# Count-window one-hots built per pair of windows in fp16: interleaved key buffer, replicated key iota held in agg, smaller out-of-window marker, b_mm/b_oh protocol per pair

A Trainium2 kernel in raw Bass, reviewed for correctness before it was run.

## The reference

~~~python
import numpy as np
import jax
import jax.numpy as jnp
def _softmax(x, axis=-1):
    return jax.nn.softmax(x, axis=axis)
def _gelu(x):
    return jax.nn.gelu(x, approximate=True)
def _silu(x):
    return jax.nn.silu(x)
def _sigmoid(x):
    return jax.nn.sigmoid(x)
def _layernorm(x, axis=-1, eps=1e-05):
    m = jnp.mean(x, axis=axis, keepdims=True)
    v = jnp.var(x, axis=axis, keepdims=True)
    return (x - m) / jnp.sqrt(v + eps)
def _scatter_add(tgt, idx, src, axis=0):
    return tgt.at[idx].add(src)
def _segment_sum(src, seg, n):
    return jax.ops.segment_sum(src, seg, n)
kernel_name = 'mk_gnn_resnorm_d4_gnn_r32_14f152'
def setup_inputs(seed: int=0):
    np.random.seed(seed)
    _w = jnp.asarray
    def _rec_inputs():
        import jax
        import jax.numpy as jnp
        _gk = jax.random.key(seed)
        x = -0.0001006 + 1 * jax.random.normal(jax.random.fold_in(_gk, 1), (3125, 96), jnp.float32)
        _s = jax.random.randint(jax.random.fold_in(_gk, 2), (50000,), 0, 3125, jnp.int32)
        _d = jax.random.randint(jax.random.fold_in(_gk, 3), (50000,), 0, 3125, jnp.int32)
        _loop = jnp.arange(3125, dtype=jnp.int32)
        src = jnp.concatenate([_s, _d, _loop])
        dst = jnp.concatenate([_d, _s, _loop])
        _o = jnp.argsort(dst, stable=True)
        src = src[_o]
        dst = dst[_o]
        edge_attr_96 = 5.93493e-05 + 1.00006 * jax.random.normal(jax.random.fold_in(_gk, 12), (103125, 96), jnp.float32)
        return (x, src, dst, edge_attr_96)
    x, src, dst, edge_attr_96 = _rec_inputs()
    def _L0_gnn_setup():
        import jax, jax.numpy as jnp
        import numpy as np
        N_NODES = 50000
        N_EDGES = 25000
        D = 96
        key = jax.random.key(seed)
        k_x, k_src, k_dst, k_ws, k_wn = jax.random.split(key, 5)
        x = jax.random.normal(k_x, (N_NODES, D), dtype=jnp.float32)
        src = jax.random.randint(k_src, (N_EDGES,), 0, N_NODES, dtype=jnp.int32)
        dst = jax.random.randint(k_dst, (N_EDGES,), 0, N_NODES, dtype=jnp.int32)
        W_self = jax.random.normal(k_ws, (D, D), dtype=jnp.float32) / np.sqrt(D)
        W_neigh = jax.random.normal(k_wn, (D, D), dtype=jnp.float32) / np.sqrt(D)
        b = jnp.zeros((D,), dtype=jnp.float32)
        return {'x': x, 'src': src, 'dst': dst, 'W_self': W_self, 'W_neigh': W_neigh, 'b': b}
    _L0_gnn_all = _L0_gnn_setup()
    _L0_gnn_in = {k: v for k, v in _L0_gnn_all.items() if k in ('W_self', 'W_neigh', 'b')}
    del _L0_gnn_all
    def _L1_gnn_setup():
        import jax, jax.numpy as jnp
        import numpy as np
        N_NODES = 50000
        N_EDGES = 25000
        IN_DIM = 96
        NUM_HEADS = 8
        HEAD_DIM = IN_DIM // NUM_HEADS
        key = jax.random.key(seed)
        ks = jax.random.split(key, 11)
        s = 1.0 / np.sqrt(IN_DIM)
        return {'x': jax.random.normal(ks[0], (N_NODES, IN_DIM), dtype=jnp.float32), 'edge_index': jax.random.randint(ks[1], (2, N_EDGES), 0, N_NODES, dtype=jnp.int64), 'edge_attr': jax.random.normal(ks[2], (N_EDGES, IN_DIM), dtype=jnp.float32), 'Wq': jax.random.normal(ks[3], (IN_DIM, IN_DIM), dtype=jnp.float32) * s, 'bq': jax.random.normal(ks[4], (IN_DIM,), dtype=jnp.float32) * s, 'Wk': jax.random.normal(ks[5], (IN_DIM, IN_DIM), dtype=jnp.float32) * s, 'bk': jax.random.normal(ks[6], (IN_DIM,), dtype=jnp.float32) * s, 'We': jax.random.normal(ks[7], (IN_DIM, IN_DIM), dtype=jnp.float32) * s, 'be': jax.random.normal(ks[8], (IN_DIM,), dtype=jnp.float32) * s, 'Wv': jax.random.normal(ks[9], (IN_DIM, IN_DIM), dtype=jnp.float32) * s, 'bv': jax.random.normal(ks[10], (IN_DIM,), dtype=jnp.float32) * s}
    _L1_gnn_all = _L1_gnn_setup()
    _L1_gnn_in = {k: v for k, v in _L1_gnn_all.items() if k in ('Wq', 'bq', 'Wk', 'bk', 'We', 'be', 'Wv', 'bv')}
    del _L1_gnn_all
    def _L2_gnn_setup():
        import jax, jax.numpy as jnp
        import numpy as np
        N_NODES = 50000
        N_EDGES = 25000
        IN_FEATS = 96
        OUT_FEATS = 96
        key = jax.random.key(seed)
        k1, k2, k3, k4, k5 = jax.random.split(key, 5)
        feat = jax.random.normal(k1, (N_NODES, IN_FEATS), dtype=jnp.float32)
        weight = jax.random.normal(k2, (IN_FEATS, OUT_FEATS), dtype=jnp.float32) * 0.05
        bias = jax.random.normal(k3, (OUT_FEATS,), dtype=jnp.float32) * 0.05
        src = jax.random.randint(k4, (N_EDGES,), 0, N_NODES, dtype=jnp.int64 if jax.config.jax_enable_x64 else jnp.int32)
        dst = jax.random.randint(k5, (N_EDGES,), 0, N_NODES, dtype=jnp.int64 if jax.config.jax_enable_x64 else jnp.int32)
        return {'feat': feat, 'weight': weight, 'bias': bias, 'src': src, 'dst': dst}
    _L2_gnn_all = _L2_gnn_setup()
    _L2_gnn_in = {k: v for k, v in _L2_gnn_all.items() if k in ('weight', 'bias')}
    del _L2_gnn_all
    def _L3_gnn_setup():
        import jax, jax.numpy as jnp
        import numpy as np
        N_NODES = 50000
        N_EDGES = 25000
        D_IN = 96
        D_OUT = 96
        key = jax.random.key(seed)
        k1, k2, k3, k4, k5, k6 = jax.random.split(key, 6)
        x = jax.random.normal(k1, (N_NODES, D_IN), dtype=jnp.float32)
        edge_index = jax.random.randint(k2, (2, N_EDGES), 0, N_NODES, dtype=jnp.int32)
        W_lin = jax.random.normal(k3, (D_OUT, D_IN), dtype=jnp.float32) * 0.1
        b_lin = jax.random.normal(k4, (D_OUT,), dtype=jnp.float32) * 0.1
        W_root = jax.random.normal(k5, (D_OUT, D_IN), dtype=jnp.float32) * 0.1
        b_root = jax.random.normal(k6, (D_OUT,), dtype=jnp.float32) * 0.1
        return {'x': x, 'edge_index': edge_index, 'W_lin': W_lin, 'b_lin': b_lin, 'W_root': W_root, 'b_root': b_root}
    _L3_gnn_all = _L3_gnn_setup()
    _L3_gnn_in = {k: v for k, v in _L3_gnn_all.items() if k in ('W_lin', 'b_lin', 'W_root', 'b_root')}
    del _L3_gnn_all
    return {'x': x, 'src': src, 'dst': dst, 'edge_attr_96': edge_attr_96, 'L0_gnn_W_self': _L0_gnn_in['W_self'], 'L0_gnn_W_neigh': _L0_gnn_in['W_neigh'], 'L0_gnn_b': _L0_gnn_in['b'], 'L1_gnn_Wq': _L1_gnn_in['Wq'], 'L1_gnn_bq': _L1_gnn_in['bq'], 'L1_gnn_Wk': _L1_gnn_in['Wk'], 'L1_gnn_bk': _L1_gnn_in['bk'], 'L1_gnn_We': _L1_gnn_in['We'], 'L1_gnn_be': _L1_gnn_in['be'], 'L1_gnn_Wv': _L1_gnn_in['Wv'], 'L1_gnn_bv': _L1_gnn_in['bv'], 'L2_gnn_weight': _L2_gnn_in['weight'], 'L2_gnn_bias': _L2_gnn_in['bias'], 'L3_gnn_W_lin': _L3_gnn_in['W_lin'], 'L3_gnn_b_lin': _L3_gnn_in['b_lin'], 'L3_gnn_W_root': _L3_gnn_in['W_root'], 'L3_gnn_b_root': _L3_gnn_in['b_root']}
def reference(x, src, dst, edge_attr_96, L0_gnn_W_self, L0_gnn_W_neigh, L0_gnn_b, L1_gnn_Wq, L1_gnn_bq, L1_gnn_Wk, L1_gnn_bk, L1_gnn_We, L1_gnn_be, L1_gnn_Wv, L1_gnn_bv, L2_gnn_weight, L2_gnn_bias, L3_gnn_W_lin, L3_gnn_b_lin, L3_gnn_W_root, L3_gnn_b_root):
    import jax
    import jax.numpy as jnp
    def _L0_gnn_ref(x, src, dst, W_self, W_neigh, b):
        import jax, jax.numpy as jnp
        import numpy as np
        N_NODES = 50000
        N_EDGES = 25000
        D = 96
        n = x.shape[0]
        msg = x[src]
        neigh_sum = jax.ops.segment_sum(msg, dst, num_segments=n)
        deg = jax.ops.segment_sum(jnp.ones(src.shape, x.dtype), dst, num_segments=n)
        h_neigh = neigh_sum / jnp.maximum(deg, 1.0)[:, None]
        return x @ W_self + h_neigh @ W_neigh + b
    def _L1_gnn_ref(x, edge_index, edge_attr, Wq, bq, Wk, bk, We, be, Wv, bv):
        import jax, jax.numpy as jnp
        import numpy as np
        N_NODES = 50000
        N_EDGES = 25000
        IN_DIM = 96
        NUM_HEADS = 8
        HEAD_DIM = IN_DIM // NUM_HEADS
        N = x.shape[0]
        H, D = (NUM_HEADS, HEAD_DIM)
        Q_h = (x @ Wq + bq).reshape(N, H, D)
        K_h = (x @ Wk + bk).reshape(N, H, D)
        V_h = (x @ Wv + bv).reshape(N, H, D)
        E = (edge_attr @ We + be).reshape(-1, H, D)
        src_idx = edge_index[0]
        dst_idx = edge_index[1]
        src = K_h[src_idx]
        dest = Q_h[dst_idx]
        score = src * dest / jnp.sqrt(jnp.asarray(D, x.dtype))
        score = score * E
        score = jnp.exp(jnp.clip(score.sum(-1, keepdims=True), -5.0, 5.0))
        msg = V_h[src_idx] * score
        wV = jax.ops.segment_sum(msg, dst_idx, num_segments=N)
        Z = jax.ops.segment_sum(score, dst_idx, num_segments=N)
        h_out = wV / (Z + 1e-06)
        return h_out.reshape(N, H * D)
    def _L2_gnn_ref(feat, weight, bias, src, dst):
        import jax, jax.numpy as jnp
        import numpy as np
        N_NODES = 50000
        N_EDGES = 25000
        IN_FEATS = 96
        OUT_FEATS = 96
        N = feat.shape[0]
        ones = jnp.ones(src.shape, dtype=feat.dtype)
        out_deg = jnp.clip(jax.ops.segment_sum(ones, src, num_segments=N), 1.0)
        in_deg = jnp.clip(jax.ops.segment_sum(ones, dst, num_segments=N), 1.0)
        feat_n = feat * (out_deg ** (-0.5))[:, None]
        agg = jax.ops.segment_sum(feat_n[src], dst, num_segments=N)
        rst = agg @ weight
        rst = rst * (in_deg ** (-0.5))[:, None]
        return rst + bias
    def _L3_gnn_ref(x, edge_index, W_lin, b_lin, W_root, b_root):
        import jax, jax.numpy as jnp
        import numpy as np
        N_NODES = 50000
        N_EDGES = 25000
        D_IN = 96
        D_OUT = 96
        src, dst = (edge_index[0], edge_index[1])
        n = x.shape[0]
        deg = jax.ops.segment_sum(jnp.ones(src.shape[0], dtype=x.dtype), dst, num_segments=n)
        dinv = jax.lax.rsqrt(jnp.maximum(deg, 1.0))
        norm = dinv[src] * dinv[dst]
        h = x @ W_lin.T + b_lin
        msgs = h[src] * norm[:, None]
        agg = jax.ops.segment_sum(msgs, dst, num_segments=n)
        out = agg + x @ W_root.T + b_root
        return jax.nn.relu(out)
    edge_index = jnp.stack([src, dst])
    x = _layernorm(x + _L0_gnn_ref(x, src, dst, L0_gnn_W_self, L0_gnn_W_neigh, L0_gnn_b), axis=-1)
    x = _layernorm(x + _L1_gnn_ref(x, edge_index, edge_attr_96, L1_gnn_Wq, L1_gnn_bq, L1_gnn_Wk, L1_gnn_bk, L1_gnn_We, L1_gnn_be, L1_gnn_Wv, L1_gnn_bv), axis=-1)
    x = _layernorm(x + _L2_gnn_ref(x, L2_gnn_weight, L2_gnn_bias, src, dst), axis=-1)
    x = _layernorm(x + _L3_gnn_ref(x, edge_index, L3_gnn_W_lin, L3_gnn_b_lin, L3_gnn_W_root, L3_gnn_b_root), axis=-1)
    return x
_drawn_inputs = setup_inputs
def setup_inputs(seed=0):
    import zlib
    import numpy as np
    out = dict(_drawn_inputs(seed))
    spreads = {'L0_gnn_b': (0.0, 0.1)}
    factors = {}
    for name, (base, spread) in spreads.items():
        noise = np.random.default_rng([zlib.crc32(name.encode()), seed]).standard_normal(out[name].shape)
        drawn = base * np.exp(spread * noise) if base else spread * noise
        out[name] = jnp.asarray(drawn.astype(out[name].dtype))
    for name, factor in factors.items():
        out[name] = (out[name] * factor).astype(out[name].dtype)
    return out
~~~

## The kernel before

This version passed the check below.

Parts that the change does not touch are left out, as marked.

~~~python
import concourse.bass as bass
from concourse import mybir
from contextlib import ExitStack
def residual_gnn_kernel(nc, x_in, src_in, dst_in, ea_in, w_self, w_neigh, w_kvq, w_edge, w_gcn, w_lin_root, out, n_nodes, n_edges):
    fp32, bf16, i32 = mybir.dt.float32, mybir.dt.bfloat16, mybir.dt.int32
    fp16, u8 = mybir.dt.float16, mybir.dt.uint8
    ALU, ACT, AX = mybir.AluOpType, mybir.ActivationFunctionType, mybir.AxisListType.X
    P = 128
    D = 96
    H = 8
    HD = D // H
    NB = x_in.shape[0] // P
    NR = NB * P
    NT = src_in.shape[1]
    G = 5
    CG = 6
    CT = G * CG
    C = NT // CT
    HT = CT // 2
    KV_RING = 6
    EA_RING = 3
    USED0 = KV_RING + 1
    LAG = 2
    QSCALE = float(HD) ** -0.5
    PAD_DST = 1 << 20
    LAST_BASE = NR - P
    PASSES_MAX = (n_nodes - 1) // P + 1
    NH = (n_nodes + P - 1) // P
    SW = 16
    BT = 3
    BC = NT // BT
    NP = NB // 2
    KV_PIECES = 4
    KEYS = NH * SW
    ACT_H = 15
    ctx = ExitStack()
    with ctx:
        def sb(name, shape, dt=fp32):
            return ctx.enter_context(nc.sbuf_tensor(name, shape, dt))
        def pb(name, shape, dt=fp32):
            return ctx.enter_context(nc.psum_tensor(name, shape, dt))
        def sem(name):
            return ctx.enter_context(nc.semaphore(name))
        kv_tab = nc.dram_tensor("kv_tab", [NR, 2 * D], fp32, kind="Internal").ap()
        q_tab = nc.dram_tensor("q_tab", [NR, 3 * D], bf16, kind="Internal").ap()
        t2_tab = nc.dram_tensor("t2_tab", [NR, D], fp32, kind="Internal").ap()
        t3_tab = nc.dram_tensor("t3_tab", [NR, D], fp32, kind="Internal").ap()
        WA = D + 1
        WT = D + H
        sums = {0: nc.dram_tensor("sum0", [NR, WA], fp32, kind="Internal").ap(),
                1: nc.dram_tensor("sum1", [NR, WT], fp32, kind="Internal").ap(),
                2: nc.dram_tensor("sum2", [NR, WA], fp32, kind="Internal").ap(),
                3: nc.dram_tensor("sum3", [NR, WA], fp32, kind="Internal").ap()}
        tables = {0: x_in, 2: t2_tab, 3: t3_tab}
        def rows(ap):
            return ap.rearrange("(b p) d -> p b d", p=P)
        ident = sb("ident", [P, P])
        ident_b = sb("ident_b", [P, P], bf16)
        iota_i = sb("iota_i", [P, P], i32)
        iota_f = sb("iota_f", [P, P])
        key_i = sb("key_i", [P, KEYS], i32)
        iota_h = sb("iota_h", [P, KEYS], fp16)
        ones = sb("ones", [P, P])
        iota_6 = sb("iota_6", [P, P, 2 * BT], bf16)
        lo_h = sb("lo_h", [P, NT], bf16)
        zero_b = sb("zero_b", [P, P], bf16)
        first_f = sb("first_f", [1, BC])
        first_i = sb("first_i", [1, BC + 2], i32)
        degsum = sb("degsum", [P, 1])
        bad_f = sb("bad_f", [1, 1])
        bad_i = sb("bad_i", [1, 1], i32)
        carry = sb("carry", [P, BC])
        carry_h = sb("carry_h", [P, BC], bf16)
        outpart = sb("outpart", [P, NH])
        src_all = sb("src_all", [P, NT], i32)
        dst_all = sb("dst_all", [P, NT], i32)
        dst_f = sb("dst_f", [P, NT])
        slot0 = sb("slot0", [P, NT])
        slot = sb("slot", [P, NT])
        key = slot
        cmin = sb("cmin", [P, 2 * C])
        cred = sb("cred", [C, 2])
        cwide = sb("cwide", [C, 2, P])
        base0 = sb("base0", [P, C])
        base_f = sb("base_f", [1, C])
        base_i = sb("base_i", [1, C + 1], i32)
        span_f = sb("span_f", [1, C])
        span_m = sb("span_m", [1, 1])
        span_i = sb("span_i", [1, 1], i32)
        xa = sb("xa", [P, NB, D])
        ya = sb("ya", [P, NB, D])
        agg = sb("agg", [P, NB, WT])
        stat = sb("stat", [P, 6, NB])
        outdeg = sb("outdeg", [P, NB])
        indeg = sb("indeg", [P, NB])
        dinv_out = sb("dinv_out", [P, NB])
        dinv_in = sb("dinv_in", [P, NB])
        parts = sb("parts", [P, NB, 3 * D + 2], bf16)
        MID, LOW, HIGH, ONE = 0, D, 2 * D, 3 * D
        counts = sb("counts", [P, NH, NH * P], u8)
        area = sb("area", [P, NB * 3 * D])
        kv_new = area[:, 0:NB * 2 * D].rearrange("p (b d) -> p b d", d=2 * D)
        at = 0
        def carve(n):
            nonlocal at
            at += n
            return area[:, at - n:at]
        kv = carve(KV_RING * G * 2 * D).rearrange("p (r g d) -> p r g d", r=KV_RING, g=G)
        rows_a = area[:, 0:KV_RING * G * WA].rearrange("p (r g d) -> p r g d", r=KV_RING, g=G)
        prod = carve(2 * G * D).rearrange("p (u n) -> p u n", u=2)
        oh = (agg[:, :, :].rearrange("p b d -> p (b d)")[:, 0:2 * G * P]
              .rearrange("p (u g n) -> p u g n", u=2, g=G))
        ea = (ya[:, :, :].rearrange("p b d -> p (b d)")[:, 0:EA_RING * G * P]
              .rearrange("p (r n) -> p r n", r=EA_RING))
        r3 = area[:, NH * P:][:, 0:NB * D].rearrange("p (b d) -> p b d", d=D)
        block_b = area[:, 0:NH * P].bitcast(bf16).rearrange("p (u h n) -> p u h n", u=2, h=NH)
        BR = 4
        key_oh = area[:, 0:BR * BT * KEYS // 2].bitcast(bf16).rearrange("p (u t n) -> p u t n", u=BR, t=BT)
        lo_oh = area[:, BR * BT * KEYS // 2:][:, 0:BR * BT * P].bitcast(bf16).rearrange("p (u n t) -> p u n t", u=BR, n=P)
        carry_oh = area[:, BR * BT * (KEYS // 2 + P):][:, 0:NH * BC // 2].bitcast(bf16).rearrange("p (h c) -> p h c", h=NH)
        w_self_t = sb("w_self_t", [D + 1, D])
        w_neigh_t = sb("w_neigh_t", [D, D])
        w_kvq_t = sb("w_kvq_t", [D + 1, 3 * D])
        w_edge_t = sb("w_edge_t", [D + 1, D])
        w_gcn_t = sb("w_gcn_t", [D + 1, D])
        w_lr_t = sb("w_lr_t", [D + 1, 2 * D])
        xs = sb("xs", [P, 2, 4, D])
        xT = sb("xT", [D + 1, 2, 4 * P])
        bn = sb("bn", [P, NB, 6])
        idx = sb("idx", [P, 2, HT], i32)
        oh_b = sb("oh_b", [P, 2, G, P], bf16)
        ohT = sb("ohT", [P, 2, G, P], bf16)
        q_land = sb("q_land", [P, 3 * D], bf16)
        q_win = sb("q_win", [P, 3 * D], bf16)
        sc = sb("sc", [P, 2, G * H])
        msg = sb("msg", [P, 2, G, WT])
        flush = sb("flush", [P, WT])
        lo_f = dst_f
        oh_hi = sb("oh_hi", [P, 2, G, NB], bf16)
        bank = [pb(f"bank{i}", [P, 512]) for i in range(8)]
        E_ps = [bank[0], bank[1]]
        Q_ps = [bank[2], bank[3]]
        T_ps = [bank[4][:, :].bitcast(bf16), bank[5][:, :].bitcast(bf16)]
        acc = bank[6]
        N_t = [bank[0], bank[1]]
        N_o = [bank[2], bank[3]]
        N_4 = [bank[2], bank[3], bank[6], bank[7]]
        N_2 = [bank[4], bank[5]]
        s_in_x, s_in_e, s_in_w, s_zeroed = sem("in_x"), sem("in_e"), sem("in_w"), sem("zeroed")
        s_zeros = sem("zeros_ready")
        s_pool = sem("pool_step")
# ... lines 152 to 155 left out
        s_deg_oh, s_deg_mm = sem("deg_onehot"), sem("deg_summed")
        b_clear, b_oh, b_mm, b_wr = (sem("counts_clear"), sem("window_onehot"), sem("window_summed"),
                                            sem("window_written"))
        d_go, d_cv, d_ca, d_mm, d_ea, d_st, d_ev = (sem("dense_parts"), sem("dense_block_dve"), sem("dense_block_act"),
# ... lines 160 to 178 left out
        L = {k: Agg(k) for k in range(4)}
        A = L[1]
# ... lines 181 to 192 left out
        NL = 18
# ... lines 194 to 196 left out
        SPLIT = 4
# ... lines 198 to 217 left out
        def _(sp):
            sp.dma_start(dst_all[:, :], dst_in).then_inc(s_in_e, 16)
            sp.dma_start(src_all[:, :], src_in).then_inc(s_in_e, 16)
            sp.dma_start(xa[:, :, :], rows(x_in)).then_inc(s_in_x, 16)
            for t, w in ((w_self_t, w_self), (w_neigh_t, w_neigh), (w_kvq_t, w_kvq), (w_edge_t, w_edge),
# ... lines 223 to 225 left out
            for k in range(4):
                w = sums[k].shape[1]
                sp.dma_start(sums[k].rearrange("(p b) d -> p (b d)", p=P),
                             agg[:, :, :].rearrange("p b d -> p (b d)")[:, 0:NB * w]).then_inc(s_zeroed, 16)
            npass = passes(sp)
            def aggregate(k):
# ... lines 232 to 284 left out
            def load_sums(k, w):
                sp.wait_ge(sums_whole[k], 1)
                sp.dma_start(agg[:, :, 0:w], rows(sums[k])).then_inc(sums_loaded[k], 16)
            bad = load_bad(sp)
            with sp.If(bad):
# ... lines 290 to 304 left out
            for half in (slice(0, NP), slice(NP, NB)):
                sp.dma_start(agg[:, half, 0:WT], rows(sums[1])[:, half, :]).then_inc(sums_half[half.start // NP], 16)
            with sp.If(bad):
                sp.wait_ge(s_t2, 1)
# ... lines 309 to 328 left out
        def _(pool):
            nc.gpsimd.memset(ident[:, :], 0.0).then_inc(s_pool, 1)
            nc.gpsimd.iota(iota_i[:, :], [[1, P]], base=0, channel_multiplier=0).then_inc(s_pool, 1)
            nc.gpsimd.iota(key_i[:, :], [[1, KEYS]], base=0, channel_multiplier=0).then_inc(s_pool, 1)
            pool.wait_ge(s_pool, 1)
            nc.gpsimd.affine_select(out=ident[:, :], in_=ident[:, :], compare_op=ALU.not_equal, fill=1.0, base=0,
# ... lines 335 to 379 left out
            def attention():
                pool.wait_ge(s_kv_stored, 16 * KV_PIECES)
                with pool.Fori(0, npass) as p:
                    with pool.Fori(0, C) as c:
                        gathers(A, pool.snap(p * C + c), kv_tab, kv, 2 * D)
            pool.wait_ge(s_zeroed, 64)
            bad = load_bad(pool)
            with pool.If(bad):
# ... lines 388 to 394 left out
        def _(act):
            nc.scalar.preload_act_table(ACT.Sqrt)
            act.wait_ge(b_clear, 1)
            act.wait_ge(b_oh, 1)
            def write_window(c, u, first):
                act.wait_ge(b_mm, c + BR + 1)
                act.wait_ge(b_wr, c + BR)
                nc.scalar.copy(counts[:, :, bass.ds(first, SW)],
                               bank[u][:, 0:KEYS].rearrange("p (h n) -> p h n", n=SW)).then_inc(b_wr, 1)
            with act.Fori(0, BC // BR) as i:
                firsts = load_firsts(act, i * BR)
# ... lines 406 to 408 left out
            for w in range(BC % BR):
                write_window(BC // BR * BR + w, w, firsts[w])
            def dense(m, beside=None):
                def convert(b, u):
                    act.wait_ge(d_mm, b + (m * NH + 1))
# ... lines 414 to 438 left out
            npass = passes(act)
            def node(m, ins, out2=None):
                def stage(i, u):
                    act.wait_ge(n_tr, i + (m * NP + 1))
# ... lines 443 to 496 left out
            nc.scalar.copy(ea[D:D + 1, :, :].rearrange("p r n -> p (r n)"),
                           ones[D:D + 1, 0:1].broadcast_to([1, EA_RING * G * P])).then_inc(A.go, 1)
            node(1, [xa], kv_new)
            a = A
# ... lines 501 to 541 left out
            for b in range(NL, NB):
                last = nc.scalar.activation(agg[:, b, 0:D], ya[:, b, :], ACT.Identity, bias=stat[:, 5, b:b + 1],
                                            scale=stat[:, 4, b:b + 1])
            last.then_inc(s_split_act, 1)
            for part, step in ((HIGH, 1), (MID, 2)):
                for blocks, ready in ((slice(0, NL), step), (slice(NL, NB), step + 1)):
                    if part == HIGH and blocks.start:
                        act.wait_ge(s_split_act, 1)
                    else:
                        act.wait_ge(s_split, ready)
                    nc.scalar.copy(parts[:, blocks, part:part + D], agg[:, blocks, 0:D]).then_inc(s_split_act, 1)
            def norm(b):
                return nc.scalar.activation(xa[:, bass.ds(b, 1), :].rearrange("p o d -> p (o d)"),
# ... lines 555 to 558 left out
                    norm(b)
            with act.Else():
                dense(1, norm)
            norm(NH).then_inc(s_norm, 1)
            node(2, [agg])
            normalise()
            node(3, [xa], r3)
            with act.If(bad):
                act.nop()
            with act.Else():
                dense(2)
            normalise()
        @block.tensor
        def _(pe):
            pe.wait_ge(s_ident, 1)
            pe.wait_ge(s_prep, 4)
            for m in range(2):
                last = nc.tensor.transpose(bank[m][0:C, 0:P], cmin[:, m * C:(m + 1) * C], ident[:, :])
            last.then_inc(s_prep_pe, 1)
            pe.wait_ge(s_prep, 8)
            for m in range(2):
                last = nc.tensor.transpose(bank[2 + m][:, 0:C], cwide[:, m, :], ident[0:C, 0:C])
            last.then_inc(s_prep_pe, 1)
            pe.wait_ge(s_prep, 15)
            nc.tensor.matmul(bank[4][:, 0:BC], ones[0:1, :], first_f[0:1, :], start=True, stop=True).then_inc(s_prep_pe, 1)
            def window(c, w):
                bank_w = bank[w % BR][:, 0:KEYS]
                pe.wait_ge(b_oh, c + 1)
                pe.wait_ge(b_wr, c + 1)
                for t in range(BT):
                    nc.tensor.matmul(bank_w, lo_oh[:, w // 2, :, (w % 2) * BT + t], key_oh[:, w % BR, t, :],
                                     start=(t == 0), stop=False, skip_group_check=True)
                before = (w - 1) % (2 * BR)
                nc.tensor.matmul(bank_w.rearrange("p (h n) -> p h n", n=SW)[:, :, 0],
                                 lo_oh[:, before // 2, :, (before % 2) * BT + BT - 1],
                                 carry_oh[:, :, bass.ds(c, 1)].rearrange("p h o -> p (h o)"),
                                 start=False, stop=True, skip_group_check=True).then_inc(b_mm, 1)
            with pe.Fori(0, BC // (2 * BR)) as i:
                for w in range(2 * BR):
                    window(i * (2 * BR) + w, w)
            for w in range(BC % (2 * BR)):
                window(BC // (2 * BR) * (2 * BR) + w, w)
            def dense(m):
                if m == 0:
                    pe.wait_ge(s_pool_split, 5)
                pe.wait_ge(d_go, m + 1)
                def product(b, u):
                    n = b + m * NH
                    pe.wait_ge(d_ca, n + 1)
                    pe.wait_ge(d_cv, n + 1)
                    pe.wait_ge(d_ev, n + 1)
                    for h in range(NH):
                        last = nc.tensor.matmul(N_o[u][:, 0:ONE + 1], block_b[:, u, h, :], parts[:, h, 0:ONE + 1],
                                                start=(h == 0), stop=(h == NH - 1))
                    last.then_inc(d_mm, 1)
                with pe.Fori(0, NH // 2) as i:
                    for u in range(2):
                        product(i * 2 + u, u)
                product(NH - 1, 0)
            def out_degrees():
                pe.wait_ge(s_deg_oh, 1)
                nc.tensor.matmul(bank[7][:, 0:NB], zero_b[:, :], zero_b[:, 0:NB], start=True, stop=False,
                                 skip_group_check=True)
                with pe.Fori(0, NT // (2 * G)) as i:
                    for u in range(2):
                        pe.wait_ge(s_deg_oh, i * 2 + u + 2)
                        for j in range(G):
                            last = nc.tensor.matmul(bank[7][:, 0:NB], oh_b[:, u, j, :], oh_hi[:, u, j, :],
                                                    start=False, stop=False, skip_group_check=True)
                        last.then_inc(s_deg_mm, 1)
            npass = passes(pe)
            def aggregate(k):
                a = L[k]
                with pe.Fori(0, npass) as p:
                    with pe.Fori(0, C) as c:
                        it = pe.snap(p * C + c)
                        pe.wait_ge(a.flush_ready, p * (C + 1) + c + 1)
                        for g in range(CG):
# ... lines 637 to 639 left out
                            for j in range(G):
                                last = nc.tensor.matmul(acc[:, 0:WA], oh[:, g % 2, j, :], rows_a[:, r, j, 0:WA],
                                                        start=(g == 0 and j == 0), stop=(g == CG - 1 and j == G - 1))
                            last.then_inc(a.used, 1)
            def node(m, products):
                ins = 1 + max(k for terms in products for k, _, _ in terms)
                def transposes(i, u):
                    pe.wait_ge(n_staged, i + (m * NP + 1))
                    pe.wait_ge(n_xT, i + (m * NP + 1))
                    for k in range(2 * ins):
                        last = nc.tensor.transpose(N_t[u][0:D, k * P:(k + 1) * P], xs[:, u, k, :], ident[:, :])
                    last.then_inc(n_tr, 1)
                deep = len(products) == 2
                def product(i, u, slot):
# ... lines 654 to 659 left out
                    for terms, out_bank in zip(products, ((N_4 if deep else N_o)[slot], N_2[u])):
                        for q in range(2):
                            for j, (k, w, w_rows) in enumerate(terms):
                                n = w.shape[1]
                                last = nc.tensor.matmul(out_bank[:, q * n:(q + 1) * n],
                                                        xT[0:w_rows, u, (2 * k + q) * P:(2 * k + q + 1) * P], w,
                                                        start=(j == 0), stop=(j == len(terms) - 1))
# ... lines 667 to 676 left out
            pe.wait_ge(s_degsum, 1)
            nc.tensor.matmul(bank[4][0:1, 0:1], degsum[:, :], ones[:, 0:1], start=True, stop=True).then_inc(s_total, 1)
            bad = load_bad(pe)
            with pe.If(bad):
# ... lines 681 to 695 left out
            def products(it, g):
# ... lines 697 to 712 left out
                for j in range(G):
                    for part in range(3):
                        last = nc.tensor.matmul(Q_ps[u][:, j * D:(j + 1) * D], ohT[:, u, j, :],
                                                q_win[:, part * D:(part + 1) * D],
                                                start=(part == 0), stop=(part == 2))
# ... lines 718 to 745 left out
        def _(dve):
# ... lines 747 to 753 left out
            V = nc.vector
            V.memset(agg[:, :, :], 0.0).then_inc(s_zeros, 1)
            for s_ in (n_tr, n_xT, n_mm, n_ev, n_ea):
                V.sem_inc(s_, 2)
# ... lines 758 to 761 left out
            V.sem_inc(b_wr, BR)
            V.sem_inc(b_mm, BR)
            for s_ in (d_mm, d_ev):
                V.sem_inc(s_, 2)
            for s_ in (A.oh32, A.ohT_ps, A.ohT_sb, A.q_done, A.t1, A.t2, A.seg):
                V.sem_inc(s_, 2)
            prep = Steps(s_prep)
            dve.wait_ge(s_in_e, 32)
            prep(V.tensor_copy(dst_f[:, :], dst_all[:, :]))
            prep(V.tensor_reduce(cmin[:, 0:C], dst_f[:, :].rearrange("p (c t) -> p c t", t=CT), AX, ALU.min))
            prep(V.scalar_tensor_tensor(out=slot0[:, :], in0=dst_f[:, :], scalar=float(PAD_DST), in1=dst_f[:, :],
                                        op0=ALU.is_lt, op1=ALU.mult))
            prep(V.tensor_reduce(cmin[:, C:2 * C], slot0[:, :].rearrange("p (c t) -> p c t", t=CT), AX, ALU.max))
            dve.wait_ge(s_prep_pe, 1)
            prep(V.tensor_reduce(cred[:, 0:1], bank[0][0:C, 0:P], AX, ALU.min))
            prep(V.tensor_reduce(cred[:, 1:2], bank[1][0:C, 0:P], AX, ALU.max))
            for m in range(2):
                prep(V.tensor_copy(cwide[:, m, :], cred[:, m:m + 1].broadcast_to([C, P])))
            dve.wait_ge(s_prep_pe, 2)
            prep(V.tensor_copy(base0[:, :], bank[2][:, 0:C]))
            prep(V.tensor_tensor(span_f[:, :], bank[3][0:1, 0:C], base0[0:1, :], ALU.subtract))
            prep(V.tensor_reduce(span_m[:, :], span_f[:, :], AX, ALU.max))
            prep(V.tensor_tensor(slot0[:, :].rearrange("p (c t) -> p c t", t=CT),
                                 dst_f[:, :].rearrange("p (c t) -> p c t", t=CT),
                                 base0[:, :].unsqueeze(2).broadcast_to([P, C, CT]), ALU.subtract))
            prep(V.memset(base_i[:, :], 0))
            V.tensor_copy(span_i[:, :], span_m[:, :]).then_inc(s_base, 1)
            prep(V.memset(ones[:, :], 1.0))
            prep(V.tensor_scalar(first_f[:, :], dst_f[0:1, :].rearrange("p (c t) -> p c t", t=BT)[:, :, 0], float(n_nodes),
                                 None, ALU.min))
            dve.wait_ge(s_ident, 1)
            prep(V.tensor_copy(ident_b[:, :], ident[:, :]))
            prep(V.tensor_copy(iota_f[:, :], iota_i[:, :]))
            prep(V.tensor_copy(iota_h[:, :], key_i[:, :]))
            prep(V.memset(zero_b[:, :], 0.0))
            prep(V.tensor_scalar(dst_all[:, :], src_all[:, :], P - 1, None, ALU.bitwise_and))
            prep(V.tensor_scalar(src_all[:, :], src_all[:, :], 7, None, ALU.logical_shift_right))
            prep(V.tensor_copy(lo_h[:, :], dst_all[:, :]))
            prep(V.tensor_copy(iota_6[:, :, :], iota_f[:, :].unsqueeze(2).broadcast_to([P, P, 2 * BT])))
            dve.wait_ge(s_prep_pe, 3)
            prep(V.memset(first_i[:, :], 0))
            prep(V.tensor_copy(first_i[:, 0:BC], first_f[:, :]))
            prep(V.tensor_tensor(key[:, :].rearrange("p (c t) -> p c t", t=BT),
                                 dst_f[:, :].rearrange("p (c t) -> p c t", t=BT),
                                 bank[4][:, 0:BC].unsqueeze(2).broadcast_to([P, BC, BT]), ALU.subtract))
            tile_before = dst_f[:, :].rearrange("p (c t) -> p c t", t=BT)[:, 0:BC - 1, BT - 1]
            prep(V.memset(carry[:, :], float(PAD_DST)))
            prep(V.tensor_tensor(carry[:, 1:BC], tile_before, bank[4][:, 1:BC], ALU.not_equal))
            prep(V.scalar_tensor_tensor(out=carry[:, 1:BC], in0=carry[:, 1:BC], scalar=float(PAD_DST),
                                        in1=src_all[:, :].rearrange("p (c t) -> p c t", t=BT)[:, 0:BC - 1, BT - 1],
                                        op0=ALU.mult, op1=ALU.add))
            prep(V.tensor_copy(carry_h[:, :], carry[:, :]))
            prep(V.tensor_scalar(dst_f[:, :], key[:, :], float(SW), float(PAD_DST), ALU.is_ge, ALU.mult))
            prep(V.tensor_tensor(dst_f[:, :], dst_f[:, :], key[:, :], ALU.add))
            prep(V.tensor_scalar(key[:, :], key[:, :], 0.0, float(PAD_DST), ALU.is_lt, ALU.mult))
            prep(V.tensor_tensor(dst_f[:, :], dst_f[:, :], key[:, :], ALU.add))
            prep(V.scalar_tensor_tensor(out=key[:, :], in0=src_all[:, :], scalar=float(SW), in1=dst_f[:, :],
                                        op0=ALU.mult, op1=ALU.add))
            def onehot(dst, width, vals, at):
                return V.tensor_tensor(dst, iota_f[:, 0:width].unsqueeze(1).broadcast_to([P, G, width]),
                                       vals[:, bass.ds(at, G)].unsqueeze(2).broadcast_to([P, G, width]), ALU.is_equal)
            def window_onehots(c, w):
                dve.wait_ge(b_mm, c + 1)
                if w % 2 == 0:
                    V.tensor_tensor(lo_oh[:, w // 2, :, :], iota_6[:, :, :],
                                    lo_h[:, bass.ds(c * BT, 2 * BT)].unsqueeze(1).broadcast_to([P, P, 2 * BT]), ALU.is_equal)
                for t in range(BT):
                    last = V.tensor_scalar(key_oh[:, w % BR, t, :], iota_h[:, :], key[:, bass.ds(c * BT + t, 1)], None,
                                           ALU.is_equal)
                last.then_inc(b_oh, 1)
            st = prep
            st(V.memset(lo_oh[:, BR - 1, :, :], 0.0))
            for h in range(NH):
                last = V.tensor_scalar(carry_oh[:, h, :], carry_h[:, :], float(h), None, ALU.is_equal)
            st(last)
            dve.wait_ge(b_clear, 1)
            with dve.Fori(0, BC // (2 * BR)) as i:
                for w in range(2 * BR):
                    window_onehots(i * (2 * BR) + w, w)
            for w in range(BC % (2 * BR)):
                window_onehots(BC // (2 * BR) * (2 * BR) + w, w)
            dve.wait_ge(b_wr, BC + BR)
            def dense(m, tail=None):
                def convert(b, u):
                    dve.wait_ge(d_mm, b + (m * NH + 1))
                    V.tensor_copy(block_b[:, u, ACT_H:NH, :], counts[:, ACT_H:NH, bass.ds(b * P, P)]).then_inc(d_cv, 1)
                def evict(b, u):
                    n = b + m * NH
                    row = agg[:, bass.ds(b, 1), 0:D].rearrange("p o d -> p (o d)")
                    dve.wait_ge(d_mm, n + 3)
                    dve.wait_ge(d_ea, n + 1)
                    scale = dinv_in[:, bass.ds(b, 1)] if m else 1.0
                    V.scalar_tensor_tensor(out=row, in0=N_o[u][:, MID:MID + D], scalar=scale, in1=row,
                                           op0=ALU.mult, op1=ALU.add).then_inc(d_st, 1)
                    dve.wait_ge(d_st, n + 1)
                    V.scalar_tensor_tensor(out=row, in0=N_o[u][:, LOW:LOW + D], scalar=scale, in1=row,
                                           op0=ALU.mult, op1=ALU.add).then_inc(d_ev, 1)
                def step(b, u, more=True):
                    evict(b, u)
                    if more:
# ... lines 862 to 874 left out
            def out_degrees():
                st = Steps(deg_step)
                st(V.tensor_copy(lo_f[:, :], dst_all[:, :]))
                st(V.tensor_scalar(slot[:, :], slot0[:, :], float(n_nodes), float(PAD_DST), ALU.is_ge, ALU.mult))
                st(V.tensor_tensor(slot[:, :], slot[:, :], src_all[:, :], ALU.add))
                V.sem_inc(s_deg_oh, 1)
                V.sem_inc(s_deg_mm, 2)
                with dve.Fori(0, NT // (2 * G)) as i:
                    for u in range(2):
                        dve.wait_ge(s_deg_mm, i * 2 + u + 1)
                        onehot(oh_b[:, u, :, :], P, lo_f, (i * 2 + u) * G)
                        onehot(oh_hi[:, u, :, :], NB, slot, (i * 2 + u) * G).then_inc(s_deg_oh, 1)
                dve.wait_ge(s_deg_mm, NT // G + 2)
                st(V.tensor_scalar(outdeg[:, :], bank[7][:, 0:NB], 1.0, None, ALU.max))
            npass = passes(dve)
            def start_pass_state(k):
# ... lines 891 to 895 left out
            def open_pass(k, p):
                a = L[k]
                st = Steps(a.step, p * 3 + 2 if k == 1 else p * 4 + 3)
                st(V.tensor_scalar(base_i[0:1, 1:C + 1], base_f[:, :], float(LAST_BASE), None, ALU.min))
                if k != 1:
                    st(V.memset(flush[:, :], 0.0))
                    V.sem_inc(a.flush_ready, 1)
                V.sem_inc(a.pass_ready, 1)
            def close_pass(k, p):
# ... lines 905 to 908 left out
                st = Steps(L[k].step, p * 3 + 3 if k == 1 else p * 4 + 5)
                st(V.tensor_scalar(slot[:, :], slot[:, :], float(-P), None, ALU.add))
                st(V.tensor_scalar(base_f[:, :], base_f[:, :], float(P), None, ALU.add))
            def copy_window(a, p, c, n, w):
                dve.wait_ge(a.flushed, (p * (C + 1) + c + 1) * 16)
# ... lines 914 to 935 left out
            def deviations(y):
# ... lines 937 to 942 left out
                roots[0] += 1
                V.tensor_scalar(stat[:, 2, :], stat[:, 1, :], 1.0 / D, 1e-5, ALU.mult, ALU.add).then_inc(s_sqrt_in, 1)
                st(V.tensor_tensor(stat[:, 0, :], even, odd, ALU.add))
                st(V.tensor_scalar(stat[:, 0, :], stat[:, 0, :], 0.5, None, ALU.mult))
# ... lines 947 to 950 left out
                st(V.scalar_tensor_tensor(out=stat[:, 1, :], in0=stat[:, 0, :], scalar=-1.0, in1=stat[:, 3, :],
                                          op0=ALU.mult, op1=ALU.mult))
            def layer_norm(y, dst, dst_ready=None):
                deviations(y)
                V.sem_inc(s_norm_in, 1)
# ... lines 956 to 1004 left out
            def scaled_edge_sums(k):
                aggregate(k)
                dve.wait_ge(sums_loaded[k], 16)
                V.tensor_tensor(agg[:, :, 0:D], agg[:, :, 0:D], wide(dinv_in[:, :]), ALU.mult).then_inc(s_scaled, 1)
                dve.wait_ge(s_scaled, k - 1)
            dve.wait_ge(s_zeroed, 64)
            st(V.memset(agg[:, NH:NB, :], 0.0))
            st(V.memset(parts[:, :, ONE:ONE + 1], 1.0))
            dense(0)
            V.reduce_sum(degsum[:, :], agg[:, :, D:WA].rearrange("p b o -> p (b o)"), AX).then_inc(s_degsum, 1)
            dve.wait_ge(s_total, 1)
            st(V.tensor_scalar(bad_f[:, :], bank[4][0:1, 0:1], float(n_edges), None, ALU.not_equal))
# ... lines 1017 to 1031 left out
            def split_queries(i, pairs, blocks, left, banks):
                n = i * (SPLIT // 2)
                for u in range(pairs):
                    V.tensor_scalar(parts[:, bass.ds((i + u) * 2, 2), HIGH:HIGH + D], pair(banks[u]), QSCALE, None,
                                    ALU.mult).then_inc(n_split, 1)
                for u in range(pairs):
                    two = bass.ds((i + u) * 2, 2)
# ... lines 1039 to 1044 left out
            Q_STEPS = NP // 2 * SPLIT + 3
# ... lines 1046 to 1048 left out
            def scores(it, g):
# ... lines 1050 to 1053 left out
                V.tensor_tensor(pr, kv[:, r, :, 0:D], E_ps[u][:, 0:G * D].rearrange("p (g d) -> p g d", g=G),
                                ALU.mult).then_inc(a.t1, 1)
            def reduce_scores(it, g):
                u, n = g % 2, it * CG + g
                dve.wait_ge(a.q_done, n + 3)
                dve.wait_ge(a.t1, n + 3)
                V.tensor_tensor(prod[:, u, :], prod[:, u, :], Q_ps[u][:, 0:G * D], ALU.mult).then_inc(a.t2, 1)
                dve.wait_ge(a.t2, n + 3)
                V.tensor_reduce(sc[:, u, :], prod[:, u, :].rearrange("p (s d) -> p s d", d=HD), AX,
                                ALU.add).then_inc(a.red, 1)
                dve.wait_ge(a.red, n + 1)
                V.tensor_scalar(sc[:, u, :], sc[:, u, :], -5.0, 5.0, ALU.max, ALU.min).then_inc(a.sc, 1)
            def messages(it, g):
                u, r, n = g % 2, g % KV_RING, it * CG + g
                dve.wait_ge(a.exp, n + 1)
                w = msg[:, u, :, D:WT].unsqueeze(3).broadcast_to([P, G, H, HD])
                V.tensor_tensor(msg[:, u, :, 0:D].rearrange("p g (h d) -> p g h d", h=H),
                                kv[:, r, :, D:2 * D].rearrange("p g (h d) -> p g h d", h=H), w,
                                ALU.mult).then_inc(a.used, 1)
            def slots(it, c, g):
                n = it * CG + g
# ... lines 1075 to 1077 left out
            PIECES = 3
            SLICE = -(-n_nodes // (C * PIECES))
# ... lines 1080 to 1139 left out
            V.tensor_tensor(first, ya[:, 0:NL, :], stat[:, 4, 0:NL].unsqueeze(2).broadcast_to([P, NL, D]),
                            ALU.mult).then_inc(s_split, 1)
            dve.wait_ge(s_split_act, 2)
            V.tensor_tensor(first, first, parts[:, 0:NL, HIGH:HIGH + D], ALU.subtract).then_inc(s_split, 1)
# ... lines 1144 to 1153 left out
            with dve.If(bad):
                dve.wait_ge(s_norm, norms[0])
                V.tensor_tensor(ya[:, :, :], xa[:, :, :], wide(dinv_out[:, :]), ALU.mult).then_inc(s_t2, 1)
                dve.wait_ge(s_t2, 1)
                scaled_edge_sums(2)
# ... lines 1159 to 1165 left out
            def split_linear(i, pairs, blocks, left, banks):
                n = i * (SPLIT // 2) + Q_STEPS
                for u in range(pairs):
                    two = bass.ds((i + u) * 2, 2)
                    V.tensor_tensor(ya[:, two, :], pair(banks[u]), dinv_in[:, two].unsqueeze(2).broadcast_to([P, 2, D]),
                                    ALU.mult).then_inc(n_ev, 1)
                dve.wait_ge(n_ev, i + (3 * NP + pairs + 2))
                V.tensor_copy(parts[:, blocks, HIGH:HIGH + D], ya[:, blocks, :]).then_inc(n_split, 1)
# ... lines 1174 to 1181 left out
            def residual3(b, n, dense_row=True):
                t = (n - 2 * NH) * 3
                row = blk(ya, b)
                if dense_row:
                    dve.wait_ge(d_ev, n + 3)
                V.tensor_tensor(row, blk(agg, b), blk(r3, b), ALU.add).then_inc(d_tail, 1)
                dve.wait_ge(d_tail, t + 1)
                V.scalar_tensor_tensor(out=row, in0=row, scalar=0.0, in1=blk(xa, b), op0=ALU.max,
# ... lines 1190 to 1200 left out
def kernel(x, src, dst, edge_attr_96, L0_gnn_W_self, L0_gnn_W_neigh, L0_gnn_b, L1_gnn_Wq, L1_gnn_bq, L1_gnn_Wk, L1_gnn_bk,
# ... lines 1202 to 1207 left out
    P, NR, NT, E, N = 128, 26 * 128, 810, 103125, 3125
    A = np.asarray
# ... lines 1210 to 1234 left out
    args = [nc.dram_tensor(n, list(a.shape), mb.dt.from_np(a.dtype), kind="ExternalInput").ap() for n, a in arrays.items()]
    out = nc.dram_tensor("out", [N, 96], mb.dt.float32, kind="ExternalOutput").ap()
# ... lines 1237 to 1240 left out
~~~

## The change

The counting phase builds, for each window of three edge tiles, a one-hot of (source block, destination offset), which TensorE multiplies with the one-hot of the low source bits. The change replaces three per-tile `tensor_scalar` compares per window with one `tensor_tensor` compare for two windows (six tiles), laid out like `lo_oh` with the tile index innermost and all operands 16-bit. The keys move to an fp16 tensor `key_h`, so the out-of-window marker shrinks from 2^20 to `OUTSIDE = 8192.0` and offsets are capped at `SW` first. The six-fold replicated iota `key_6` borrows `agg`, which is idle after its zeros have been stored.

~~~diff
--- before.py
+++ after.py
@@ -31,8 +31,9 @@
     BC = NT // BT
     NP = NB // 2
     KV_PIECES = 4
     KEYS = NH * SW
+    OUTSIDE = 8192.0
     ACT_H = 15
     ctx = ExitStack()
     with ctx:
         def sb(name, shape, dt=fp32):
@@ -58,9 +59,9 @@
         ident_b = sb("ident_b", [P, P], bf16)
         iota_i = sb("iota_i", [P, P], i32)
         iota_f = sb("iota_f", [P, P])
         key_i = sb("key_i", [P, KEYS], i32)
-        iota_h = sb("iota_h", [P, KEYS], fp16)
+        key_h = sb("key_h", [P, NT], fp16)
         ones = sb("ones", [P, P])
         iota_6 = sb("iota_6", [P, P, 2 * BT], bf16)
         lo_h = sb("lo_h", [P, NT], bf16)
         zero_b = sb("zero_b", [P, P], bf16)
@@ -114,11 +115,13 @@
               .rearrange("p (r n) -> p r n", r=EA_RING))
         r3 = area[:, NH * P:][:, 0:NB * D].rearrange("p (b d) -> p b d", d=D)
         block_b = area[:, 0:NH * P].bitcast(bf16).rearrange("p (u h n) -> p u h n", u=2, h=NH)
         BR = 4
-        key_oh = area[:, 0:BR * BT * KEYS // 2].bitcast(bf16).rearrange("p (u t n) -> p u t n", u=BR, t=BT)
-        lo_oh = area[:, BR * BT * KEYS // 2:][:, 0:BR * BT * P].bitcast(bf16).rearrange("p (u n t) -> p u n t", u=BR, n=P)
-        carry_oh = area[:, BR * BT * (KEYS // 2 + P):][:, 0:NH * BC // 2].bitcast(bf16).rearrange("p (h c) -> p h c", h=NH)
+        key_oh = area[:, 0:BR * BT * KEYS // 2].bitcast(fp16).rearrange("p (u n t) -> p u n t", u=BR // 2, n=KEYS)
+        key_6 = (agg[:, :, :].rearrange("p b d -> p (b d)")[:, 0:BT * KEYS].bitcast(fp16)
+                 .rearrange("p (n t) -> p n t", n=KEYS))
+        lo_oh = area[:, BR * BT * KEYS // 2:][:, 0:BR * BT * P].bitcast(fp16).rearrange("p (u n t) -> p u n t", u=BR, n=P)
+        carry_oh = area[:, BR * BT * (KEYS // 2 + P):][:, 0:NH * BC // 2].bitcast(fp16).rearrange("p (h c) -> p h c", h=NH)
         w_self_t = sb("w_self_t", [D + 1, D])
         w_neigh_t = sb("w_neigh_t", [D, D])
         w_kvq_t = sb("w_kvq_t", [D + 1, 3 * D])
         w_edge_t = sb("w_edge_t", [D + 1, D])
@@ -585,9 +588,10 @@
                 bank_w = bank[w % BR][:, 0:KEYS]
                 pe.wait_ge(b_oh, c + 1)
                 pe.wait_ge(b_wr, c + 1)
                 for t in range(BT):
-                    nc.tensor.matmul(bank_w, lo_oh[:, w // 2, :, (w % 2) * BT + t], key_oh[:, w % BR, t, :],
+                    nc.tensor.matmul(bank_w, lo_oh[:, w // 2, :, (w % 2) * BT + t],
+                                     key_oh[:, w // 2 % (BR // 2), :, (w % 2) * BT + t],
                                      start=(t == 0), stop=False, skip_group_check=True)
                 before = (w - 1) % (2 * BR)
                 nc.tensor.matmul(bank_w.rearrange("p (h n) -> p h n", n=SW)[:, :, 0],
                                  lo_oh[:, before // 2, :, (before % 2) * BT + BT - 1],
@@ -791,9 +795,10 @@
                                  None, ALU.min))
             dve.wait_ge(s_ident, 1)
             prep(V.tensor_copy(ident_b[:, :], ident[:, :]))
             prep(V.tensor_copy(iota_f[:, :], iota_i[:, :]))
-            prep(V.tensor_copy(iota_h[:, :], key_i[:, :]))
+            dve.wait_ge(s_zeroed, 64)
+            prep(V.tensor_copy(key_6[:, :, :], key_i[:, :].unsqueeze(2).broadcast_to([P, KEYS, 2 * BT])))
             prep(V.memset(zero_b[:, :], 0.0))
             prep(V.tensor_scalar(dst_all[:, :], src_all[:, :], P - 1, None, ALU.bitwise_and))
             prep(V.tensor_scalar(src_all[:, :], src_all[:, :], 7, None, ALU.logical_shift_right))
             prep(V.tensor_copy(lo_h[:, :], dst_all[:, :]))
@@ -804,32 +809,32 @@
             prep(V.tensor_tensor(key[:, :].rearrange("p (c t) -> p c t", t=BT),
                                  dst_f[:, :].rearrange("p (c t) -> p c t", t=BT),
                                  bank[4][:, 0:BC].unsqueeze(2).broadcast_to([P, BC, BT]), ALU.subtract))
             tile_before = dst_f[:, :].rearrange("p (c t) -> p c t", t=BT)[:, 0:BC - 1, BT - 1]
-            prep(V.memset(carry[:, :], float(PAD_DST)))
+            prep(V.memset(carry[:, :], OUTSIDE))
             prep(V.tensor_tensor(carry[:, 1:BC], tile_before, bank[4][:, 1:BC], ALU.not_equal))
-            prep(V.scalar_tensor_tensor(out=carry[:, 1:BC], in0=carry[:, 1:BC], scalar=float(PAD_DST),
+            prep(V.scalar_tensor_tensor(out=carry[:, 1:BC], in0=carry[:, 1:BC], scalar=OUTSIDE,
                                         in1=src_all[:, :].rearrange("p (c t) -> p c t", t=BT)[:, 0:BC - 1, BT - 1],
                                         op0=ALU.mult, op1=ALU.add))
             prep(V.tensor_copy(carry_h[:, :], carry[:, :]))
-            prep(V.tensor_scalar(dst_f[:, :], key[:, :], float(SW), float(PAD_DST), ALU.is_ge, ALU.mult))
+            prep(V.tensor_scalar(key[:, :], key[:, :], float(SW), None, ALU.min))
+            prep(V.tensor_scalar(dst_f[:, :], key[:, :], float(SW), OUTSIDE, ALU.is_ge, ALU.mult))
             prep(V.tensor_tensor(dst_f[:, :], dst_f[:, :], key[:, :], ALU.add))
-            prep(V.tensor_scalar(key[:, :], key[:, :], 0.0, float(PAD_DST), ALU.is_lt, ALU.mult))
+            prep(V.tensor_scalar(key[:, :], key[:, :], 0.0, OUTSIDE, ALU.is_lt, ALU.mult))
             prep(V.tensor_tensor(dst_f[:, :], dst_f[:, :], key[:, :], ALU.add))
-            prep(V.scalar_tensor_tensor(out=key[:, :], in0=src_all[:, :], scalar=float(SW), in1=dst_f[:, :],
+            prep(V.scalar_tensor_tensor(out=key_h[:, :], in0=src_all[:, :], scalar=float(SW), in1=dst_f[:, :],
                                         op0=ALU.mult, op1=ALU.add))
             def onehot(dst, width, vals, at):
                 return V.tensor_tensor(dst, iota_f[:, 0:width].unsqueeze(1).broadcast_to([P, G, width]),
                                        vals[:, bass.ds(at, G)].unsqueeze(2).broadcast_to([P, G, width]), ALU.is_equal)
             def window_onehots(c, w):
-                dve.wait_ge(b_mm, c + 1)
                 if w % 2 == 0:
+                    dve.wait_ge(b_mm, c + 2)
                     V.tensor_tensor(lo_oh[:, w // 2, :, :], iota_6[:, :, :],
                                     lo_h[:, bass.ds(c * BT, 2 * BT)].unsqueeze(1).broadcast_to([P, P, 2 * BT]), ALU.is_equal)
-                for t in range(BT):
-                    last = V.tensor_scalar(key_oh[:, w % BR, t, :], iota_h[:, :], key[:, bass.ds(c * BT + t, 1)], None,
-                                           ALU.is_equal)
-                last.then_inc(b_oh, 1)
+                    V.tensor_tensor(key_oh[:, w // 2 % (BR // 2), :, :], key_6[:, :, :],
+                                    key_h[:, bass.ds(c * BT, 2 * BT)].unsqueeze(1).broadcast_to([P, KEYS, 2 * BT]),
+                                    ALU.is_equal).then_inc(b_oh, 2)
             st = prep
             st(V.memset(lo_oh[:, BR - 1, :, :], 0.0))
             for h in range(NH):
                 last = V.tensor_scalar(carry_oh[:, h, :], carry_h[:, :], float(h), None, ALU.is_equal)
~~~

## The check

The check is the build for the chip, then a run in the instruction-level simulator with its race detector on. The run must end, and the outputs must be finite and agree with the reference within bounds. The ways it can end:

A. it passes
B. a data race: two accesses to the same memory (SBUF, PSUM or DRAM) that nothing orders, a PSUM bank conflict among them
C. a semaphore race: a wait that different increments can meet, or an increment or clear that is not ordered with a wait and can change what the wait sees
D. deadlock or hang: instructions wait on each other for ever, whether the build finds the cycle, the simulator stops, or the run times out
E. NaN or inf turns up in an output or on the way
F. wrong values: finite, but they differ from the reference by more than the check allows
G. a read of memory that was never written or still holds another tile's data, or an access out of bounds
H. the build refuses the kernel: no space, an operand or instruction that the hardware rules do not allow, or a check of the builder such as low-precision accumulation
I. the chip stops the program with an error

## The review, before the run

Numbers used: NT=810, BT=3, BC=270, BR=4, KEYS=400, NH=25, NB=26.

**Ring reuse of `key_oh`.** There are now two pair buffers, indexed `w // 2 % (BR // 2)`. Pair c, c+1 overwrites what windows c-4 and c-3 read. `b_mm` starts at 4 and is k+5 after window k. `dve.wait_ge(b_mm, c + 2)` therefore means window c-3 has finished, which is exactly enough. The old `c + 1` would have been one short. At c=0 and c=2 the preload of 4 passes. At c=4 the wait is for 6, so windows 0 and 1 are done.

**Ring reuse of `lo_oh`.** Four pairs make eight windows. The last reader of the old pair is window c-6, through `before`, and it is finished at c-3. The zeroed slot 3 is read by window 0 and rewritten at c=6 under a wait of 8, so that is safe.

**`b_oh` counts.** The increment is 2 per even window. 33 trips of 8 plus 6 leftover windows give 135 pairs, or 270 in all. PE waits for c+1: an even c passes at c+2 and an odd c at the same value. ACT's `wait_ge(b_oh, 1)` passes at 2, after all preparation. The `lo_oh` write still precedes the incrementing instruction on the same engine, as before.

**Liveness.** DVE at c needs PE through c-3. That needs `b_oh` ≥ c-2, already posted, and ACT's write of window c-7. There is no cycle.

**`agg` as host of `key_6`.** It takes 1200 fp32 columns, blocks 0 to 11.
- The zero stores read `agg`, and the new `dve.wait_ge(s_zeroed, 64)` covers all four of them. SP issues them after `s_zeros`, which DVE posts earlier, so the wait cannot block.
- Later, ACT's first dense write to `agg` follows `b_oh` → `b_mm` → ACT.
- Dense rewrites columns 0:97 of blocks 0 to 24: HIGH and ONE are adjacent, and `degsum` needs that column. Block 25 is cleared again.
- Columns 97:104 keep leftovers, but layer 1 reloads `0:WT` from `sums[1]`.
- The remaining doubt is whether Pool's hidden split of `xa` uses `agg` as scratch. Pool's visible `wait_ge(s_zeroed, 64)` comes much later, and DVE clears block 25 without waiting on `s_pool_split`, so `ya` or another buffer is more likely.

**Shapes.**
- `key_oh` is 2·400·6 = 4800 halves, the same 2400 words as before.
- `lo_oh` and `carry_oh` keep their extents, ending at 7311 of 7488.
- The last slice of `key_h` is 804:810.
- PE selects `(w % 2) * BT + t` from both operands, and both are now fp16, as is `carry_oh` in the fourth matmul.

**Numerics.**
- In-window keys reach 24·16+15 = 399, exact in fp16.
- Padding has dst 2^20. The new `ALU.min` caps it at 16, so the marker plus key stays near 8608, far below the fp16 limit. Without the cap it would overflow.
- A negative offset of at least -3125 gives at least 5067, still above 399.
- `carry_h` in bf16 rounds 8192+24 to 8192, which matches no block. `carry` column 0 is `OUTSIDE`.
- Padding src must be an ordinary row index. The gathers and `out_degrees` rely on dst for exclusion, so it should be.

**`s_prep` numbering.** PE waits for 4, 8 and 15. The extra `prep` comes after all of those. Replacing `iota_h` by `key_6` keeps one step.

**SBUF.** `key_h` costs 820 bytes more than `iota_h`. The listed tensors sum to about 210,640 bytes per partition, and about 211,300 with 32-byte padding. The Trainium skill's SBUF page gives roughly 208 KiB (212,992) usable. It is tight but fits.

**Least trusted place.** `.then_inc(b_oh, 2)` deserves the least trust. The Trainium skill's overview says compute semaphores increment by 1, and every other visible compute instruction does so. Larger steps elsewhere use `V.sem_inc`. If the builder accepts an added value, the counts work; a refusal would come at build.

Chances: A 77%, B 6%, C 1%, D 2%, E 1%, F 3%, G 1%, H 8%, I 1%.

Forecast: A.

## The result

The version passed the check. It also gave the right result on a Trainium2 chip.

## An earlier try

An earlier version of this change produced NaN or inf:

~~~text
NonfiniteError: key_h has 222000 nonfinite elements, 72.265625%
~~~

From that version to this one:

~~~diff
--- before.py
+++ after.py
@@ -26,18 +26,19 @@
     LAST_BASE = NR - P
     PASSES_MAX = (n_nodes - 1) // P + 1
     NH = (n_nodes + P - 1) // P
     SW = 16
     BT = 3
     BC = NT // BT
     NP = NB // 2
     KV_PIECES = 4
     KEYS = NH * SW
+    OUTSIDE = 8192.0
     ACT_H = 15
     ctx = ExitStack()
     with ctx:
         def sb(name, shape, dt=fp32):
             return ctx.enter_context(nc.sbuf_tensor(name, shape, dt))
         def pb(name, shape, dt=fp32):
             return ctx.enter_context(nc.psum_tensor(name, shape, dt))
         def sem(name):
             return ctx.enter_context(nc.semaphore(name))
@@ -803,27 +804,28 @@
             prep(V.tensor_copy(lo_h[:, :], dst_all[:, :]))
             prep(V.tensor_copy(iota_6[:, :, :], iota_f[:, :].unsqueeze(2).broadcast_to([P, P, 2 * BT])))
             dve.wait_ge(s_prep_pe, 3)
             prep(V.memset(first_i[:, :], 0))
             prep(V.tensor_copy(first_i[:, 0:BC], first_f[:, :]))
             prep(V.tensor_tensor(key[:, :].rearrange("p (c t) -> p c t", t=BT),
                                  dst_f[:, :].rearrange("p (c t) -> p c t", t=BT),
                                  bank[4][:, 0:BC].unsqueeze(2).broadcast_to([P, BC, BT]), ALU.subtract))
             tile_before = dst_f[:, :].rearrange("p (c t) -> p c t", t=BT)[:, 0:BC - 1, BT - 1]
-            prep(V.memset(carry[:, :], float(PAD_DST)))
+            prep(V.memset(carry[:, :], OUTSIDE))
             prep(V.tensor_tensor(carry[:, 1:BC], tile_before, bank[4][:, 1:BC], ALU.not_equal))
-            prep(V.scalar_tensor_tensor(out=carry[:, 1:BC], in0=carry[:, 1:BC], scalar=float(PAD_DST),
+            prep(V.scalar_tensor_tensor(out=carry[:, 1:BC], in0=carry[:, 1:BC], scalar=OUTSIDE,
                                         in1=src_all[:, :].rearrange("p (c t) -> p c t", t=BT)[:, 0:BC - 1, BT - 1],
                                         op0=ALU.mult, op1=ALU.add))
             prep(V.tensor_copy(carry_h[:, :], carry[:, :]))
-            prep(V.tensor_scalar(dst_f[:, :], key[:, :], float(SW), float(PAD_DST), ALU.is_ge, ALU.mult))
+            prep(V.tensor_scalar(key[:, :], key[:, :], float(SW), None, ALU.min))
+            prep(V.tensor_scalar(dst_f[:, :], key[:, :], float(SW), OUTSIDE, ALU.is_ge, ALU.mult))
             prep(V.tensor_tensor(dst_f[:, :], dst_f[:, :], key[:, :], ALU.add))
-            prep(V.tensor_scalar(key[:, :], key[:, :], 0.0, float(PAD_DST), ALU.is_lt, ALU.mult))
+            prep(V.tensor_scalar(key[:, :], key[:, :], 0.0, OUTSIDE, ALU.is_lt, ALU.mult))
             prep(V.tensor_tensor(dst_f[:, :], dst_f[:, :], key[:, :], ALU.add))
             prep(V.scalar_tensor_tensor(out=key_h[:, :], in0=src_all[:, :], scalar=float(SW), in1=dst_f[:, :],
                                         op0=ALU.mult, op1=ALU.add))
             def onehot(dst, width, vals, at):
                 return V.tensor_tensor(dst, iota_f[:, 0:width].unsqueeze(1).broadcast_to([P, G, width]),
                                        vals[:, bass.ds(at, G)].unsqueeze(2).broadcast_to([P, G, width]), ALU.is_equal)
             def window_onehots(c, w):
                 if w % 2 == 0:
                     dve.wait_ge(b_mm, c + 2)
~~~

## Which parts matter

Each of these was run through the same check:

- the change without its part at lines 808 to 810 (from `prep(V.memset(carry[:, :], float(PAD_DST)))`) of the kernel before: passed the check

## Why

**fp16 key range.** The earlier try decides this place. Its error counts 222000 elements at 72.265625%, so 307200 were read. That is 128 · 400 · 6, the broadcast operand of one `key_oh` compare, and dividing by KEYS leaves 555 bad keys out of 768.

The input has 128 · 810 − 103125 = 555 padding edges, exactly that many. So the bad keys are very probably the padding in the last pair, tiles 804 to 809, beside 213 finite real keys.

Padding has a large `dst`; the code reserves `PAD_DST`, 2^20, for it. Its offset is then about 2^20 − 3125, and the old marker adds up to 2^20 more. Both are far above fp16's 65504. The tensor this replaced as the compare's scalar, `key`, was fp32, so the same numbers did no harm before.

Two lines repair it together. `prep(V.tensor_scalar(key[:, :], key[:, :], float(SW), None, ALU.min))` caps the offset at 16, and `OUTSIDE` makes the marker 8192. Padding then lands at 8208 plus 16 times its source block. By arithmetic, the cap alone leaves at least 2^20 + 16 and the smaller marker alone leaves about 2^20 − 3125 + 8192; both still overflow (neither run separately). Keys inside a window reach 399, exact in fp16.

**`carry`.** The run without lines 808 to 810 passed, so `OUTSIDE` there is not needed. `carry_h` is still declared bf16, which holds 2^20, and neither marker equals any h from 0 to 24.

**Ring of `key_oh`.** There are two pair buffers. The pair at c overwrites what windows c−4 and c−3 read. `b_mm` is preloaded with 4 and stands at k+5 after window k, so `dve.wait_ge(b_mm, c + 2)` means window c−3 is done. The old `c + 1` would prove only c−4 and leave a race with c−3 (not run). `lo_oh` has four pair slots, whose last old reader is window c−6, so the same wait covers it.

**`b_oh`.** 33 trips of 4 pairs plus 3 leftover pairs, at 2 each, give 270. PE's `pe.wait_ge(b_oh, c + 1)` passes for both windows of a pair after that pair's increment. By count, an increment of 1 would have left PE waiting at window 3 for a fourth increment, while DVE at c = 6 waited for window 3 to finish (not run). The build accepted `.then_inc(b_oh, 2)` on a compute instruction.

**`key_6` inside `agg`.** It covers 1200 fp32 columns, blocks 0 to 11. The stores of zeros read `agg`, and `dve.wait_ge(s_zeroed, 64)` waits for all four of them. Without it the copy could overwrite zeros still being stored (not run). No race was reported between `key_6` and later users of `agg`.

**Layout and dtype.** PE reads both one-hots with `(w % 2) * BT + t`, so the tile index agrees. `lo_oh`, `key_oh` and `carry_oh` all became fp16 together.

**Not settled.** `degsum` adds column D of every block of `agg`, and a mismatch with `n_edges` sets `bad`, which selects the per-edge path. If leftovers of `key_6` reached that column, `bad` could be set and the output could still be right. The lines that would rewrite it are left out, and the pass does not say which branch ran. Speed is not shown either.

## On a chip

Here the chip run settled the output: it was right on a Trainium2. A simulator pass alone leaves timing-dependent visibility open: PE reads `lo_oh` on the strength of an increment attached to the next Vector instruction, and the Trainium skill's VectorE page reports stale reads between consecutive Vector instructions with no semaphore, though it does not describe this cross-engine case. This rests on that page and the code; one right run does not exclude every timing.

## The review in hindsight

The forecast was right. The deciding numeric step was: "The new `ALU.min` caps it at 16, so the marker plus key stays near 8608, far below the fp16 limit. Without the cap it would overflow." The earlier try overflowed in `key_h`, with a count that, divided by KEYS, equals the padding. The ring step, "The old `c + 1` would have been one short", was also worked out with the right preload.

Two statements deserve a note. "Dense rewrites columns 0:97 of blocks 0 to 24" was stated as fact although the ACT lines that would show it are left out. The review noted that `degsum` needs column D, but did not say that a leak there could divert the kernel to its per-edge branch instead of spoiling the output.

The least-trusted place, `.then_inc(b_oh, 2)`, was accepted by the build. The doubt was reasonable, since the other visible compute instructions increment by 1.

## What to carry to other kernels

When a sentinel or a key moves from fp32 to fp16, compute the largest value that padding rows can reach, offset and marker added, and compare it with 65504. Shrinking the marker does not help if the raw padding index itself is still in the sum. Divide a non-finite count by the broadcast factor and compare it with the number of padding rows. When a ring goes from single buffers to pairs, derive the wait again from the last reader of the whole pair.
